# Two-layer decoder with self-attention, cross-attention, block-gated feed-forward and mixture of experts

A Trainium2 kernel in Tile, and a series of changes to it. Each change is traced through the code, then its result is given.

The kernel runs sixteen sequences of 128 tokens through two decoder layers, four sequences per group, and keeps all activations `x[g]` in SBUF until each group's result is stored at the end. TensorE does the projections, transposes, score products and expert matmuls into three two-slot PSUM pools. ScalarE and VectorE evacuate PSUM and compute softmaxes, norms and gates, and GpSimd does SBUF-only elementwise work such as residual adds. Weights rotate through the tagged slots of `wts`, and temporaries through the tags of `work` and `small`. The framework derives every wait from tile accesses and hands a slot on only when all accessors of its earlier tile have finished.

## The inputs

The reference program's inputs, by name, type and shape:

~~~text
x: float32 [16, 128, 256]
ctx_1024: float32 [16, 128, 256]
itok_Bx1xSx1_0_63: int32 [16, 1, 128, 1]
mask_BxSxS2_bf0: bool [16, 128, 128]
L0_attn_qk: float32 [256, 256]
L0_attn_ov: float32 [256, 256]
L0_xattn_Wq: float32 [256, 256]
L0_xattn_bq: float32 [256]
L0_xattn_Wk: float32 [256, 256]
L0_xattn_bk: float32 [256]
L0_xattn_Wv: float32 [256, 256]
L0_xattn_bv: float32 [256]
L0_ffn_w_router: float32 [256, 16]
L0_ffn_b_router: float32 [16]
L0_ffn_w1: float32 [1024, 256]
L0_ffn_b1: float32 [1024]
L0_ffn_w2: float32 [256, 1024]
L0_ffn_b2: float32 [256]
L1_attn_w_qkv: float32 [768, 256]
L1_attn_b_qkv: float32 [768]
L1_attn_w_o: float32 [256, 256]
L1_attn_b_o: float32 [256]
L1_xattn_ln_q_w: float32 [256]
L1_xattn_ln_q_b: float32 [256]
L1_xattn_w_q: float32 [256, 256]
L1_xattn_b_q: float32 [256]
L1_xattn_ln_k_w: float32 [256]
L1_xattn_ln_k_b: float32 [256]
L1_xattn_w_k: float32 [256, 256]
L1_xattn_b_k: float32 [256]
L1_xattn_ln_v_w: float32 [256]
L1_xattn_ln_v_b: float32 [256]
L1_xattn_w_v: float32 [256, 256]
L1_xattn_b_v: float32 [256]
L1_xattn_ln_o_w: float32 [256]
L1_xattn_ln_o_b: float32 [256]
L1_xattn_w_o: float32 [256, 256]
L1_xattn_b_o: float32 [256]
L1_ffn_gate_weight: float32 [8, 256]
L1_ffn_w_gate: float32 [8, 128, 256]
L1_ffn_w_up: float32 [8, 128, 256]
L1_ffn_w_down: float32 [8, 256, 128]
L1_ffn_ws_gate: float32 [256, 256]
L1_ffn_ws_up: float32 [256, 256]
L1_ffn_ws_down: float32 [256, 256]
~~~

## The kernel

This version passes the check below.

~~~python
from contextlib import ExitStack
import numpy as np
import concourse.bass as bass
import concourse.tile as tile
from concourse import mybir
from concourse._compat import with_exitstack
F32 = mybir.dt.float32
I32 = mybir.dt.int32
U8 = mybir.dt.uint8
AF = mybir.ActivationFunctionType
ALU = mybir.AluOpType
AX = mybir.AxisListType
B, S, D = 16, 128, 256
P = 128
DC = D // P
G = 4
NG = B // G
GT = G * S
H, HD = 16, 16
HC = P // HD
HA = HD + 1
NB, TOPB = 16, 4
BPC = P // 64
NE, TOPE = 8, 2
FLT_MAX = float(np.finfo(np.float32).max)
NEG_FILL = -10000000.0
EPS = 1e-05
C_IDENT, C_ROT, C_COSK, C_SINK, C_COSQ, C_SINQ, C_CAUSAL = (i * P for i in range(7))
C_HEADS = 7 * P
C_TRI16 = C_HEADS + HC
C_TRI8 = C_TRI16 + NB * NB
C_ALL = C_TRI8 + NE * NE
COLS = [
    ("L0_xattn_bq", 2), ("L0_xattn_bk", 2), ("L0_ffn_b1", 8), ("L1_attn_b_q", 2), ("L1_attn_b_k", 2),
    ("L1_xattn_ln_q_w", 2), ("L1_xattn_ln_q_b", 2), ("L1_xattn_ln_k_w", 2), ("L1_xattn_ln_k_b", 2),
    ("L1_xattn_ln_v_w", 2), ("L1_xattn_ln_v_b", 2), ("L1_xattn_ln_o_w", 2), ("L1_xattn_ln_o_b", 2),
    ("L1_xattn_b_q", 2), ("L1_xattn_b_k", 2),
]
ROWS = [
    ("L0_xattn_bv", D), ("L0_ffn_b2", D), ("L1_attn_b_v", D), ("L1_attn_b_o", D),
    ("L1_xattn_b_v", D), ("L1_xattn_b_o", D), ("L0_ffn_b_router", NB),
]
def _places(items):
    at, out = 0, {}
    for name, n in items:
        out[name] = (at, at + n)
        at += n
    return out, at
COL_AT, N_COLS = _places(COLS)
ROW_AT, N_ROWS = _places(ROWS)
@with_exitstack
def decoder(ctx: ExitStack, tc: tile.TileContext, a: dict, out: bass.AP):
    nc = tc.nc
    PSUM = bass.MemoryType.PSUM
    keep = ctx.enter_context(tc.tile_pool(name="keep", bufs=1))
    wts = ctx.enter_context(tc.tile_pool(name="wts", bufs=1))
    work = ctx.enter_context(tc.tile_pool(name="work", bufs=2))
    small = ctx.enter_context(tc.tile_pool(name="small", bufs=4))
    ps_big = ctx.enter_context(tc.tile_pool(name="ps_big", bufs=2, space=PSUM))
    ps_mid = ctx.enter_context(tc.tile_pool(name="ps_mid", bufs=2, space=PSUM))
    ps_out = ctx.enter_context(tc.tile_pool(name="ps_out", bufs=2, space=PSUM))
    consts = keep.tile([P, C_ALL], F32, name="consts")
    nc.sync.dma_start(consts, a["consts"])
    x = [keep.tile([P, G, D], F32, name=f"x{g}") for g in range(NG)]
    c = [keep.tile([P, G, D], F32, name=f"c{g}") for g in range(NG)]
    cols = keep.tile([P, N_COLS], F32, name="cols")
    rows = keep.tile([P, N_ROWS], F32, name="rows")
    mask_words = keep.tile([P, B, S // 4], I32, name="mask_words")
    mask = mask_words.bitcast(U8)
    cell_q = keep.tile([P, B], I32, name="cell_q")
    def load(name, n_chunks, width, tag, bufs=None):
        t = wts.tile([P, n_chunks, width], F32, tag=tag, name=name, bufs=bufs)
        nc.sync.dma_start(t, a[name])
        return t
    def load_seqs(dst, src, g):
        nc.sync.dma_start(dst[g], src[g * G : (g + 1) * G].rearrange("b s d -> s b d"))
    load_seqs(x, a["x"], 0)
    qk = load("qk", DC, D, "wa", 8)
    ov = load("ov", DC, D, "wa", 8)
    for g in range(1, NG):
        load_seqs(x, a["x"], g)
    nc.sync.dma_start(cols, a["cols"])
    nc.sync.dma_start(rows, a["rows"].partition_broadcast(P))
    nc.sync.dma_start(mask_words, a["mask"])
    for g in range(NG):
        load_seqs(c, a["ctx"], g)
    nc.sync.dma_start(cell_q, a["cell_q"])
    ident = consts[:, C_IDENT : C_IDENT + P]
    rot = consts[:, C_ROT : C_ROT + P]
    causal = consts[:, C_CAUSAL : C_CAUSAL + P]
    heads = consts[:, C_HEADS : C_HEADS + HC]
    def col(name, i):
        at = COL_AT[name][0] + i
        return cols[:, at : at + 1]
    def row(name):
        return rows[:, slice(*ROW_AT[name])]
    fill = keep.tile([P, 1], F32, name="fill")
    nc.vector.memset(fill, NEG_FILL)
    power = keep.tile([P, G], F32, name="power")
    nc.vector.memset(power, -0.5)
    def over_heads(t):
        return t.unsqueeze(1).to_broadcast([P, HC, t.shape[-1]])
    def along(t, n):
        return t.unsqueeze(2).to_broadcast([t.shape[0], t.shape[1], n])
    def normalise(src):
        mv = small.tile([P, G, 2], F32, tag="mv", name="mv")
        for j in range(G):
            st = small.tile([P, 6], F32, tag="st", name="st")
            nc.vector.bn_stats(st, src[:, j, :])
            nc.vector.bn_aggr(mv[:, j, :], st)
        rstd = small.tile([P, G], F32, tag="rstd", name="rstd")
        nc.gpsimd.tensor_scalar(rstd, mv[:, :, 1], EPS, None, ALU.add)
        nc.gpsimd.tensor_tensor(rstd, rstd, power, ALU.pow)
        xn = work.tile([P, G, D], F32, tag="xn", name="xn", bufs=3)
        for j in range(G):
            nc.vector.tensor_scalar(
                xn[:, j, :], src[:, j, :], mv[:, j, 0:1], rstd[:, j : j + 1], ALU.subtract, ALU.mult
            )
        return xn
    def transposed_psum(src):
        t = ps_big.tile([P, DC, GT], F32, tag="big", name="tps")
        for d in range(DC):
            for j in range(G):
                nc.tensor.transpose(t[:, d, j * S : (j + 1) * S], src[:, j, d * P : (d + 1) * P], ident)
        return t
    def transposed(src, tag="xnT"):
        t = transposed_psum(src)
        sb = work.tile([P, DC, GT], F32, tag=tag, name="srcT")
        nc.scalar.copy(sb, t)
        return sb
    def project_T(w, at, xT, evacuate):
        for e in range(DC):
            ps = ps_mid.tile([P, GT], F32, tag="mid", name="pj")
            for d in range(DC):
                nc.tensor.matmul(
                    ps, w[:, d, at + e * P : at + (e + 1) * P], xT[:, d, :], start=d == 0, stop=d == DC - 1
                )
            evacuate(e, ps)
    def project(w, at, xT, j):
        ps = ps_out.tile([P, D], F32, tag="out", name="pr")
        for d in range(DC):
            nc.tensor.matmul(
                ps, xT[:, d, j * S : (j + 1) * S], w[:, d, at : at + D], start=d == 0, stop=d == DC - 1
            )
        return ps
    def queries(w, at, xT, bias, scale):
        qT = work.tile([P, DC, GT], F32, tag="qkT", name="qT", bufs=3)
        project_T(
            w, at, xT,
            lambda e, ps: nc.vector.tensor_scalar(qT[:, e, :], ps, col(bias, e), scale, ALU.add, ALU.mult),
        )
        return qT
    def keys(w, at, xT, bias):
        kT = work.tile([P, DC, GT], F32, tag="qkT", name="kT", bufs=3)
        project_T(
            w, at, xT,
            lambda e, ps: nc.scalar.activation(kT[:, e, :], ps, AF.Identity, bias=col(bias, e)),
        )
        return kT
    def values(w, at, xT, bias):
        v = work.tile([P, G, H, HA], F32, tag="v", name="v")
        nc.gpsimd.memset(v[:, :, :, HD:HA], 1.0)
        for j in range(G):
            ps = project(w, at, xT, j)
            nc.vector.tensor_tensor(
                v[:, j, :, 0:HD],
                ps.rearrange("p (h e) -> p h e", e=HD),
                row(bias).rearrange("p (h e) -> p h e", e=HD),
                ALU.add,
            )
        return v
    def attention(qT, kT, v, j, masked=None, cap=None, to=None):
        o = ps_out.tile([P, H, HA], F32, tag="out", name="o")
        for e in range(DC):
            kb = work.tile([P, HC, S], F32, tag="kb", name="kb", bufs=5)
            nc.gpsimd.tensor_tensor(
                kb, over_heads(kT[:, e, j * S : (j + 1) * S]), along(heads, S), ALU.mult
            )
            s = ps_big.tile([P, HC, S], F32, tag="big", name="s")
            for n in range(2):
                nc.tensor.matmul(
                    s[:, 4 * n : 4 * n + 4, :], qT[:, e, j * S : (j + 1) * S], kb[:, 4 * n : 4 * n + 4, :],
                    start=True, stop=True,
                )
            p = work.tile([P, HC, S], F32, tag="p", name="p", bufs=3)
            if masked is not None:
                nc.vector.copy_predicated(
                    s, over_heads(masked), fill.unsqueeze(2).to_broadcast([P, HC, S])
                )
            if cap is not None:
                nc.vector.tensor_tensor(p, s, over_heads(cap), ALU.min)
                s = p
            m = small.tile([P, HC], F32, tag="m", name="m")
            nc.vector.tensor_reduce(m, s, AX.X, ALU.max)
            nc.vector.tensor_tensor(p, s, along(m, S), ALU.subtract)
            nc.scalar.activation(p, p, AF.Exp)
            pT = work.tile([P, HC, S], F32, tag="pT", name="pT")
            for n in range(2):
                t = ps_mid.tile([P, 4, S], F32, tag="mid", name="pt")
                for h in range(4):
                    nc.tensor.transpose(t[:, h, :], p[:, 4 * n + h, :], ident)
                nc.scalar.copy(pT[:, 4 * n : 4 * n + 4, :], t)
            for h in range(HC):
                nc.tensor.matmul(
                    o[:, e * HC + h, :], pT[:, h, :], v[:, j, e * HC + h, :], start=True, stop=True
                )
        r = small.tile([P, H], F32, tag="r", name="r")
        nc.vector.reciprocal(r, o[:, :, HD])
        if to is None:
            to = work.tile([P, D], F32, tag="on", name="on", bufs=3)
        nc.vector.tensor_tensor(
            to.rearrange("p (h e) -> p h e", e=HD), o[:, :, 0:HD], along(r, HD), ALU.mult
        )
        return to
    def top_k(scores, n, k, tri_at):
        tri = consts[:, tri_at : tri_at + n * n].rearrange("p (e f) -> p e f", f=n)
        shape = [P, G, n, n]
        other = scores.unsqueeze(2).to_broadcast(shape)
        own = scores.unsqueeze(3).to_broadcast(shape)
        gt = work.tile(shape, F32, tag="p", name="gt", bufs=3)
        eq = work.tile(shape, F32, tag="p", name="eq", bufs=3)
        nc.vector.tensor_tensor(gt, other, own, ALU.is_gt)
        nc.vector.tensor_tensor(eq, other, own, ALU.is_equal)
        nc.gpsimd.tensor_tensor(eq, eq, tri.unsqueeze(1).to_broadcast(shape), ALU.mult)
        nc.gpsimd.tensor_tensor(gt, gt, eq, ALU.add)
        rank = small.tile([P, G, n], F32, tag=f"rank{n}", name="rank")
        nc.vector.tensor_reduce(rank, gt, AX.X, ALU.add)
        sel = small.tile([P, G, n], F32, tag=f"sel{n}", name="sel")
        nc.vector.tensor_scalar(sel, rank, float(k), None, ALU.is_lt)
        return sel
    def per_token_T(t, n):
        ps = ps_mid.tile([n, GT], F32, tag="mid", name="ptt")
        for j in range(G):
            nc.tensor.matmul(ps[:, j * S : (j + 1) * S], t[:, j, :], ident, start=True, stop=True)
        sb = small.tile([n, GT], F32, tag="ptT", name="ptT", bufs=1)
        nc.scalar.copy(sb, ps)
        return sb
    def router(w, xT, n):
        ps = ps_out.tile([P, G, n], F32, tag="out", name="rt")
        for j in range(G):
            for d in range(DC):
                nc.tensor.matmul(
                    ps[:, j, :], xT[:, d, j * S : (j + 1) * S], w[:, d, :], start=d == 0, stop=d == DC - 1
                )
        return ps
    w_q0 = load("L0_q", DC, D, "wa", 8)
    w_k0 = load("L0_k", DC, D, "wa", 8)
    w_v0 = load("L0_v", DC, D, "wa", 8)
    for g in range(NG):
        xn = normalise(x[g])
        xT = transposed(xn)
        qT = work.tile([P, DC, GT], F32, tag="qkT", name="qT0", bufs=3)
        project_T(qk, 0, xT, lambda e, ps: nc.scalar.mul(qT[:, e, :], ps, 0.0625))
        for j in range(G):
            js = slice(j * S, (j + 1) * S)
            v = work.tile([P, D], F32, tag="on", name="v1", bufs=3)
            nc.scalar.copy(v, project(ov, 0, xT, j))
            s = ps_mid.tile([P, S], F32, tag="mid", name="s0")
            for d in range(DC):
                nc.tensor.matmul(s, qT[:, d, js], xT[:, d, js], start=d == 0, stop=d == DC - 1)
            p = work.tile([P, S], F32, tag="p0", name="p0")
            nc.vector.tensor_tensor(p, s, causal, ALU.min)
            m = small.tile([P, 1], F32, tag="m0", name="m0")
            nc.vector.tensor_reduce(m, p, AX.X, ALU.max, negate=True)
            total = small.tile([P, 1], F32, tag="total", name="total")
            nc.scalar.activation(p, p, AF.Exp, bias=m, accum_out=total)
            t = ps_mid.tile([P, S], F32, tag="mid", name="pt0")
            nc.tensor.transpose(t, p, ident)
            pT = work.tile([P, S], F32, tag="pT0", name="pT0")
            nc.scalar.copy(pT, t)
            o = ps_out.tile([P, D], F32, tag="out", name="o0")
            nc.tensor.matmul(o, pT, v, start=True, stop=True)
            r = small.tile([P, 1], F32, tag="r0", name="r0")
            nc.vector.reciprocal(r, total)
            nc.vector.scalar_tensor_tensor(x[g][:, j, :], o, r, x[g][:, j, :], ALU.mult, ALU.add)
    w1 = load("L0_w1", DC, 4 * D, "f1")
    w2 = load("L0_w2", 8, D, "f2")
    w_r0 = load("L0_router", DC, NB, "r0")
    for g in range(NG):
        cT = transposed(c[g], tag="cT")
        kT = keys(w_k0, 0, cT, "L0_xattn_bk")
        v = values(w_v0, 0, cT, "L0_xattn_bv")
        xT = transposed(normalise(x[g]))
        qT = queries(w_q0, 0, xT, "L0_xattn_bq", 0.25)
        for j in range(G):
            on = attention(qT, kT, v, j, masked=mask[:, g * G + j, :])
            nc.gpsimd.tensor_tensor(x[g][:, j, :], x[g][:, j, :], on, ALU.add)
    w_qkv = load("L1_qkv", DC, 3 * D, "w3")
    blocks = wts.tile([NB, NB, P // BPC], F32, tag="f3", name="blocks")
    nc.vector.tensor_copy(blocks, along(ident[0:NB, 0:NB], P // BPC))
    w_o1 = load("L1_o", DC, D, "wa", 8)
    for g in range(NG):
        xT = transposed(normalise(x[g]))
        rt = router(w_r0, xT, NB)
        pr = small.tile([P, G, NB], F32, tag="pr", name="pr")
        nc.vector.tensor_tensor(
            pr, rt, row("L0_ffn_b_router").unsqueeze(1).to_broadcast([P, G, NB]), ALU.add
        )
        m = small.tile([P, G], F32, tag="mr", name="mr")
        nc.vector.tensor_reduce(m, pr, AX.X, ALU.max)
        nc.vector.tensor_tensor(pr, pr, along(m, NB), ALU.subtract)
        nc.scalar.activation(pr, pr, AF.Exp)
        nc.vector.tensor_reduce(m, pr, AX.X, ALU.add)
        nc.vector.reciprocal(m, m)
        nc.vector.tensor_tensor(pr, pr, along(m, NB), ALU.mult)
        selT = per_token_T(top_k(pr, NB, TOPB, C_TRI16), NB)
        for j in range(G):
            nc.gpsimd.tensor_tensor(x[g][:, j, :], x[g][:, j, :], row("L0_ffn_b2"), ALU.add)
        hm = []
        for f in range(8):
            if f % 2 == 0:
                hm.append(work.tile([P, 2, GT], F32, tag="kb", name="hm", bufs=5))
            hp = ps_big.tile([P, 2, GT], F32, tag="big", name="hp")
            for d in range(DC):
                nc.tensor.matmul(
                    hp[:, 0, :], w1[:, d, f * P : (f + 1) * P], xT[:, d, :], start=d == 0, stop=d == DC - 1
                )
            nc.tensor.matmul(
                hp[:, 1, :],
                blocks[:, f * BPC : (f + 1) * BPC, :].rearrange("k e r -> k (e r)"),
                selT, start=True, stop=True,
            )
            hr = work.tile([P, GT], F32, tag="tmp", name="hr", bufs=3)
            nc.scalar.activation(hr, hp[:, 0, :], AF.Relu, bias=col("L0_ffn_b1", f))
            nc.vector.tensor_tensor(hm[-1][:, f % 2, :], hp[:, 1, :], hr, ALU.mult)
        for j in range(G):
            y = ps_out.tile([P, D], F32, tag="out", name="y0")
            for f in range(8):
                nc.tensor.matmul(
                    y, hm[f // 2][:, f % 2, j * S : (j + 1) * S], w2[:, f, :], start=f == 0, stop=f == 7
                )
            nc.vector.tensor_tensor(x[g][:, j, :], x[g][:, j, :], y, ALU.add)
    w_q2 = load("L1_xq", DC, D, "wa", 8)
    w_k2 = load("L1_xk", DC, D, "wa", 8)
    w_v2 = load("L1_xv", DC, D, "wa", 8)
    w_o2 = load("L1_xo", DC, D, "wa", 8)
    w_gate = load("L1_gate", DC, NE * P, "f1")
    w_up = load("L1_up", DC, NE * P, "f2")
    w_down = load("L1_down", NE, D, "f3")
    w_r1 = load("L1_router", DC, NE, "r1")
    def output_projection(on, w, g, j, gain=None, bias=None):
        t = ps_mid.tile([P, DC, S], F32, tag="mid", name="ot")
        for d in range(DC):
            nc.tensor.transpose(t[:, d, :], on[:, d * P : (d + 1) * P], ident)
        oT = work.tile([P, DC, S], F32, tag="oT", name="oT")
        if gain is None:
            nc.scalar.copy(oT, t)
        else:
            for d in range(DC):
                nc.scalar.activation(
                    oT[:, d, :], t[:, d, :], AF.Identity, bias=col(bias, d), scale=col(gain, d)
                )
        y = project(w, 0, oT, 0)
        nc.vector.tensor_tensor(x[g][:, j, :], x[g][:, j, :], y, ALU.add)
    for g in range(NG):
        xn = normalise(x[g])
        xT = transposed(xn)
        qT = queries(w_qkv, 0, xT, "L1_attn_b_q", 0.0625)
        kT = keys(w_qkv, D, xT, "L1_attn_b_k")
        v = values(w_qkv, 2 * D, xT, "L1_attn_b_v")
        for j in range(G):
            nc.gpsimd.tensor_tensor(xn[:, j, :], xn[:, j, :], row("L1_attn_b_o"), ALU.add)
            nc.gpsimd.tensor_tensor(x[g][:, j, :], x[g][:, j, :], xn[:, j, :], ALU.add)
        for j in range(G):
            on = attention(qT, kT, v, j)
            output_projection(on, w_o1, g, j)
    def rotate(t, cos_at, sin_at):
        over = lambda at: consts[:, at : at + P].unsqueeze(1).to_broadcast([P, G, S])
        for e in range(DC):
            ps = ps_mid.tile([P, G, S], F32, tag="mid", name="rps")
            nc.tensor.matmul(ps, rot, t[:, e, :], start=True, stop=True)
            rs = work.tile([P, G, S], F32, tag="tmp", name="rs", bufs=3)
            nc.vector.tensor_tensor(rs, ps, over(sin_at), ALU.mult)
            te = t[:, e, :].rearrange("p (g s) -> p g s", s=S)
            nc.gpsimd.tensor_tensor(te, te, over(cos_at), ALU.mult)
            nc.gpsimd.tensor_tensor(te, te, rs, ALU.add)
    for g in range(NG):
        ct = transposed_psum(normalise(c[g]))
        kin = work.tile([P, DC, GT], F32, tag="cT", name="kin")
        vin = work.tile([P, DC, GT], F32, tag="cT", name="vin")
        for d in range(DC):
            for dst, n in ((kin, "k"), (vin, "v")):
                nc.scalar.activation(
                    dst[:, d, :], ct[:, d, :], AF.Identity,
                    bias=col(f"L1_xattn_ln_{n}_b", d), scale=col(f"L1_xattn_ln_{n}_w", d),
                )
        kT = keys(w_k2, 0, kin, "L1_xattn_b_k")
        rotate(kT, C_COSK, C_SINK)
        v = values(w_v2, 0, vin, "L1_xattn_b_v")
        qt = transposed_psum(normalise(normalise(x[g])))
        qin = work.tile([P, DC, GT], F32, tag="xnT", name="qin")
        for d in range(DC):
            nc.scalar.activation(
                qin[:, d, :], qt[:, d, :], AF.Identity,
                bias=col("L1_xattn_ln_q_b", d), scale=col("L1_xattn_ln_q_w", d),
            )
        qT = queries(w_q2, 0, qin, "L1_xattn_b_q", 0.25)
        rotate(qT, C_COSQ, C_SINQ)
        cell_k = work.tile([P, GT], I32, tag="cell_k", name="cell_k", bufs=1)
        nc.sync.dma_start(cell_k, a["cell_k"][:, g * GT : (g + 1) * GT].partition_broadcast(P))
        on = work.tile([P, G, D], F32, tag="xn", name="on4", bufs=3)
        for j in range(G):
            b = g * G + j
            cap = work.tile([P, S], F32, tag="cap", name="cap")
            nc.vector.tensor_scalar(
                cap, cell_k[:, j * S : (j + 1) * S], cell_q[:, b : b + 1], -0.5, ALU.is_equal, ALU.add
            )
            nc.vector.scalar_tensor_tensor(cap, cap, FLT_MAX, causal, ALU.mult, ALU.min)
            attention(qT, kT, v, j, cap=cap, to=on[:, j, :])
            nc.gpsimd.tensor_tensor(x[g][:, j, :], x[g][:, j, :], row("L1_xattn_b_o"), ALU.add)
        onn = normalise(on)
        for j in range(G):
            output_projection(onn[:, j, :], w_o2, g, j, "L1_xattn_ln_o_w", "L1_xattn_ln_o_b")
    w_shared = load("L1_shared", DC, 3 * D, "w3")
    experts = keep.tile([NE, NE, P], F32, name="experts")
    nc.vector.tensor_copy(experts, along(ident[0:NE, 0:NE], P))
    for g in range(NG):
        xT = transposed(normalise(x[g]))
        rt = router(w_r1, xT, NE)
        sc = small.tile([P, G, NE], F32, tag="sc", name="sc")
        nc.scalar.activation(sc, rt, AF.Sigmoid)
        sel = top_k(sc, NE, TOPE, C_TRI8)
        nc.vector.tensor_tensor(sel, sel, sc, ALU.mult)
        den = small.tile([P, G], F32, tag="den", name="den")
        nc.vector.tensor_reduce(den, sel, AX.X, ALU.add)
        nc.vector.tensor_scalar(den, den, 1e-20, None, ALU.add)
        nc.vector.reciprocal(den, den)
        nc.vector.tensor_tensor(sel, sel, along(den, NE), ALU.mult)
        nc.vector.tensor_scalar(sel, sel, 2.5, None, ALU.mult)
        wT = per_token_T(sel, NE)
        hm = []
        for f in range(NE + DC):
            if f % 2 == 0:
                hm.append(work.tile([P, 2, GT], F32, tag="kb", name="hm1", bufs=5))
            if f < NE:
                pair = (w_gate, f * P), (w_up, f * P)
            else:
                pair = (w_shared, (f - NE) * P), (w_shared, D + (f - NE) * P)
            gu = ps_big.tile([P, 2, GT], F32, tag="big", name="gu")
            for n, (w, at) in enumerate(pair):
                for d in range(DC):
                    nc.tensor.matmul(
                        gu[:, n, :], w[:, d, at : at + P], xT[:, d, :], start=d == 0, stop=d == DC - 1
                    )
            h = hm[-1][:, f % 2, :]
            sg = work.tile([P, GT], F32, tag="tmp", name="sg", bufs=3)
            nc.scalar.activation(sg, gu[:, 0, :], AF.Sigmoid)
            nc.vector.tensor_tensor(sg, gu[:, 0, :], sg, ALU.mult)
            nc.vector.tensor_tensor(h, gu[:, 1, :], sg, ALU.mult)
            if f < NE:
                wb = ps_mid.tile([P, GT], F32, tag="mid", name="wb")
                nc.tensor.matmul(wb, experts[:, f, :], wT, start=True, stop=True)
                nc.vector.tensor_tensor(h, wb, h, ALU.mult)
        for j in range(G):
            y = ps_out.tile([P, D], F32, tag="out", name="y1")
            for f in range(NE + DC):
                down = w_down[:, f, :] if f < NE else w_shared[:, f - NE, 2 * D :]
                nc.tensor.matmul(
                    y, hm[f // 2][:, f % 2, j * S : (j + 1) * S], down, start=f == 0, stop=f == NE + DC - 1
                )
            nc.vector.tensor_tensor(x[g][:, j, :], x[g][:, j, :], y, ALU.add)
        nc.sync.dma_start(out[g * G : (g + 1) * G].rearrange("b s d -> s b d"), x[g])
def _constants():
    t = np.zeros((P, C_ALL), np.float32)
    t[:, C_IDENT : C_IDENT + P] = np.eye(P)
    for i in range(0, P, 2):
        t[i + 1, C_ROT + i] = -1.0
        t[i, C_ROT + i + 1] = 1.0
    inv = (1.0 / np.float32(10000.0) ** (np.arange(0, HD, 2, dtype=np.float32) / np.float32(HD))).astype(np.float32)
    inv = np.tile(np.repeat(inv, 2), HC)[:, None]
    at = np.arange(S, dtype=np.float32)[None, :]
    for cos_at, sin_at, pos in ((C_COSK, C_SINK, at), (C_COSQ, C_SINQ, at - np.float32(64))):
        angle = (pos * inv).astype(np.float32).astype(np.float64)
        t[:, cos_at : cos_at + S] = np.cos(angle)
        t[:, sin_at : sin_at + S] = np.sin(angle)
    t[:, C_CAUSAL : C_CAUSAL + S] = np.where(np.tril(np.ones((S, S), bool)), FLT_MAX, -FLT_MAX)
    t[:, C_HEADS : C_HEADS + HC] = np.arange(P)[:, None] // HD == np.arange(HC)[None, :]
    for n, at in ((NB, C_TRI16), (NE, C_TRI8)):
        t[:, at : at + n * n] = np.tril(np.ones((n, n)), -1).reshape(1, n * n)
    return t
def _layout(i):
    def chunks(w):
        w = np.asarray(w)
        return np.ascontiguousarray(w.reshape(-1, P, w.shape[1]).transpose(1, 0, 2))
    def chunks_T(w):
        return chunks(np.asarray(w).T)
    b_qkv = np.asarray(i["L1_attn_b_qkv"])
    flat = dict(i, L1_attn_b_q=b_qkv[:D], L1_attn_b_k=b_qkv[D : 2 * D], L1_attn_b_v=b_qkv[2 * D :])
    cell = np.asarray(i["itok_Bx1xSx1_0_63"]).reshape(B, S)
    down = np.asarray(i["L1_ffn_w_down"])
    return {
        "consts": _constants(),
        "x": np.ascontiguousarray(i["x"]),
        "ctx": np.ascontiguousarray(i["ctx_1024"]),
        "mask": np.ascontiguousarray(np.asarray(i["mask_BxSxS2_bf0"]).transpose(1, 0, 2)).view(np.int32),
        "cell_q": np.ascontiguousarray(cell.T),
        "cell_k": np.ascontiguousarray(cell.reshape(1, B * S)),
        "cols": np.concatenate([np.asarray(flat[n]).reshape(-1, P).T for n, _ in COLS], 1),
        "rows": np.concatenate([np.asarray(flat[n]).reshape(1, -1) for n, _ in ROWS], 1),
        "qk": chunks(i["L0_attn_qk"]),
        "ov": chunks(i["L0_attn_ov"]),
        "L0_q": chunks_T(i["L0_xattn_Wq"]),
        "L0_k": chunks_T(i["L0_xattn_Wk"]),
        "L0_v": chunks_T(i["L0_xattn_Wv"]),
        "L0_router": chunks(i["L0_ffn_w_router"]),
        "L0_w1": chunks_T(i["L0_ffn_w1"]),
        "L0_w2": chunks_T(i["L0_ffn_w2"]),
        "L1_qkv": chunks_T(i["L1_attn_w_qkv"]),
        "L1_o": chunks_T(i["L1_attn_w_o"]),
        "L1_xq": chunks_T(i["L1_xattn_w_q"]),
        "L1_xk": chunks_T(i["L1_xattn_w_k"]),
        "L1_xv": chunks_T(i["L1_xattn_w_v"]),
        "L1_xo": chunks_T(i["L1_xattn_w_o"]),
        "L1_router": chunks_T(i["L1_ffn_gate_weight"]),
        "L1_gate": chunks_T(np.asarray(i["L1_ffn_w_gate"]).reshape(NE * P, D)),
        "L1_up": chunks_T(np.asarray(i["L1_ffn_w_up"]).reshape(NE * P, D)),
        "L1_down": np.ascontiguousarray(down.transpose(2, 0, 1)),
        "L1_shared": np.concatenate([chunks_T(i[f"L1_ffn_ws_{n}"]) for n in ("gate", "up", "down")], 2),
    }
def kernel(**inputs):
    import concourse.bacc as bacc
    from concourse.bass_utils import run_bass_kernel_spmd
    nc = bacc.Bacc("TRN2", target_bir_lowering=False, num_devices=1)
    arrays, aps = {}, {}
    for name, v in _layout(inputs).items():
        arrays[f"in_{name}"] = v
        aps[name] = nc.dram_tensor(f"in_{name}", v.shape, mybir.dt.from_np(v.dtype), kind="ExternalInput").ap()
    out = nc.dram_tensor("out_x", (B, S, D), F32, kind="ExternalOutput").ap()
    with tile.TileContext(nc) as tc:
        decoder(tc, aps, out)
    r = run_bass_kernel_spmd(nc, [arrays], core_ids=[0])
    return r.results[0]["out_x"]
~~~

## The check

Each version is built for the chip and then run in the instruction-level simulator with its race detector on. The run must end, and the outputs must be finite and agree with the reference within bounds. A version can fail by a data race (a PSUM bank conflict among them), a semaphore race, a deadlock, NaN or inf, wrong values, a read of memory that it has not written, or a refusal by the build. The simulator fills memory that was never written with NaN and refuses most reads of bytes that still belong to an earlier tile. Tile gives a tile its slot at its first write; tiles of one tag take their slots in the order in which the code first writes them, while other ready work may be reordered; a deadlock over slots is found when the kernel is built.

## Change 1, to the kernel above

~~~diff
--- before.py
+++ after.py
@@ -65,8 +65,7 @@
     c = [keep.tile([P, G, D], F32, name=f"c{g}") for g in range(NG)]
     cols = keep.tile([P, N_COLS], F32, name="cols")
     rows = keep.tile([P, N_ROWS], F32, name="rows")
-    mask_words = keep.tile([P, B, S // 4], I32, name="mask_words")
-    mask = mask_words.bitcast(U8)
+    mask = keep.tile([P, B, S], U8, name="mask")
     cell_q = keep.tile([P, B], I32, name="cell_q")
     def load(name, n_chunks, width, tag, bufs=None):
         t = wts.tile([P, n_chunks, width], F32, tag=tag, name=name, bufs=bufs)
@@ -81,7 +80,7 @@
         load_seqs(x, a["x"], g)
     nc.sync.dma_start(cols, a["cols"])
     nc.sync.dma_start(rows, a["rows"].partition_broadcast(P))
-    nc.sync.dma_start(mask_words, a["mask"])
+    nc.sync.dma_start(mask, a["mask"])
     for g in range(NG):
         load_seqs(c, a["ctx"], g)
     nc.sync.dma_start(cell_q, a["cell_q"])
@@ -169,7 +168,7 @@
                 ALU.add,
             )
         return v
-    def attention(qT, kT, v, j, masked=None, cap=None, to=None):
+    def attention(qT, kT, v, j, masked=None, cap=None):
         o = ps_out.tile([P, H, HA], F32, tag="out", name="o")
         for e in range(DC):
             kb = work.tile([P, HC, S], F32, tag="kb", name="kb", bufs=5)
@@ -206,12 +205,9 @@
                 )
         r = small.tile([P, H], F32, tag="r", name="r")
         nc.vector.reciprocal(r, o[:, :, HD])
-        if to is None:
-            to = work.tile([P, D], F32, tag="on", name="on", bufs=3)
-        nc.vector.tensor_tensor(
-            to.rearrange("p (h e) -> p h e", e=HD), o[:, :, 0:HD], along(r, HD), ALU.mult
-        )
-        return to
+        on = work.tile([P, H, HD], F32, tag="on", name="on", bufs=3)
+        nc.vector.tensor_tensor(on, o[:, :, 0:HD], along(r, HD), ALU.mult)
+        return on
     def top_k(scores, n, k, tri_at):
         tri = consts[:, tri_at : tri_at + n * n].rearrange("p (e f) -> p e f", f=n)
         shape = [P, G, n, n]
@@ -253,7 +249,7 @@
         project_T(qk, 0, xT, lambda e, ps: nc.scalar.mul(qT[:, e, :], ps, 0.0625))
         for j in range(G):
             js = slice(j * S, (j + 1) * S)
-            v = work.tile([P, D], F32, tag="on", name="v1", bufs=3)
+            v = work.tile([P, D], F32, tag="v1", name="v1")
             nc.scalar.copy(v, project(ov, 0, xT, j))
             s = ps_mid.tile([P, S], F32, tag="mid", name="s0")
             for d in range(DC):
@@ -284,7 +280,9 @@
         qT = queries(w_q0, 0, xT, "L0_xattn_bq", 0.25)
         for j in range(G):
             on = attention(qT, kT, v, j, masked=mask[:, g * G + j, :])
-            nc.gpsimd.tensor_tensor(x[g][:, j, :], x[g][:, j, :], on, ALU.add)
+            nc.gpsimd.tensor_tensor(
+                x[g][:, j, :], x[g][:, j, :], on.rearrange("p h e -> p (h e)"), ALU.add
+            )
     w_qkv = load("L1_qkv", DC, 3 * D, "w3")
     blocks = wts.tile([NB, NB, P // BPC], F32, tag="f3", name="blocks")
     nc.vector.tensor_copy(blocks, along(ident[0:NB, 0:NB], P // BPC))
@@ -363,7 +361,7 @@
             nc.gpsimd.tensor_tensor(x[g][:, j, :], x[g][:, j, :], xn[:, j, :], ALU.add)
         for j in range(G):
             on = attention(qT, kT, v, j)
-            output_projection(on, w_o1, g, j)
+            output_projection(on.rearrange("p h e -> p (h e)"), w_o1, g, j)
     def rotate(t, cos_at, sin_at):
         over = lambda at: consts[:, at : at + P].unsqueeze(1).to_broadcast([P, G, S])
         for e in range(DC):
@@ -406,14 +404,13 @@
                 cap, cell_k[:, j * S : (j + 1) * S], cell_q[:, b : b + 1], -0.5, ALU.is_equal, ALU.add
             )
             nc.vector.scalar_tensor_tensor(cap, cap, FLT_MAX, causal, ALU.mult, ALU.min)
-            attention(qT, kT, v, j, cap=cap, to=on[:, j, :])
+            o = attention(qT, kT, v, j, cap=cap)
             nc.gpsimd.tensor_tensor(x[g][:, j, :], x[g][:, j, :], row("L1_xattn_b_o"), ALU.add)
+            nc.gpsimd.tensor_copy(on[:, j, :], o.rearrange("p h e -> p (h e)"))
         onn = normalise(on)
         for j in range(G):
             output_projection(onn[:, j, :], w_o2, g, j, "L1_xattn_ln_o_w", "L1_xattn_ln_o_b")
     w_shared = load("L1_shared", DC, 3 * D, "w3")
-    experts = keep.tile([NE, NE, P], F32, name="experts")
-    nc.vector.tensor_copy(experts, along(ident[0:NE, 0:NE], P))
     for g in range(NG):
         xT = transposed(normalise(x[g]))
         rt = router(w_r1, xT, NE)
@@ -449,7 +446,7 @@
             nc.vector.tensor_tensor(h, gu[:, 1, :], sg, ALU.mult)
             if f < NE:
                 wb = ps_mid.tile([P, GT], F32, tag="mid", name="wb")
-                nc.tensor.matmul(wb, experts[:, f, :], wT, start=True, stop=True)
+                nc.tensor.matmul(wb, ident[0:NE, f : f + 1].to_broadcast([NE, P]), wT, start=True, stop=True)
                 nc.vector.tensor_tensor(h, wb, h, ALU.mult)
         for j in range(G):
             y = ps_out.tile([P, D], F32, tag="out", name="y1")
@@ -492,7 +489,7 @@
         "consts": _constants(),
         "x": np.ascontiguousarray(i["x"]),
         "ctx": np.ascontiguousarray(i["ctx_1024"]),
-        "mask": np.ascontiguousarray(np.asarray(i["mask_BxSxS2_bf0"]).transpose(1, 0, 2)).view(np.int32),
+        "mask": np.ascontiguousarray(np.asarray(i["mask_BxSxS2_bf0"]).transpose(1, 0, 2)).view(np.uint8),
         "cell_q": np.ascontiguousarray(cell.T),
         "cell_k": np.ascontiguousarray(cell.reshape(1, B * S)),
         "cols": np.concatenate([np.asarray(flat[n]).reshape(-1, P).T for n, _ in COLS], 1),
~~~

The change loads `mask` as bytes, gives `v1` its own tag, makes `attention` return its own tile, which is copied into `on4`, and replaces `experts` by a broadcast column of `ident`. Two things are to be checked: whether `ident[0:NE, f : f + 1].to_broadcast([NE, P])` as stationary operand puts row `f` of `wT` on all partitions, and whether each `on[:, j, :]` is completely copied before `normalise(on)` reads it.

The new stationary operand reads partitions 0 to 7 of column `f` of `ident`, repeated by a zero step over 128 columns, so `lhsT[k, m]` is 1 where k equals `f` and 0 elsewhere, for every m. By the Trainium skill ("TensorE: Matmul & The Clock Gate") a matmul computes `lhsT.T @ rhs`. The sum over eight k therefore leaves `wT[f, t]` on all 128 partitions of `wb`.

VectorE writes all 16 × 16 = 256 columns of the tile that `attention` returns, and one GpSimd `tensor_copy` per `j` moves them into `on[:, j, :]`. `normalise(on)` reads `src[:, j, :]` on VectorE. The framework tracks each read after write on `on4` and emits the wait, so every slice is complete when it is read. With three `on` slots, the fourth tile's write waits for the first tile's copy.

`v1` has one writer, `nc.scalar.copy`, and one reader, the matmul into `o0`, which frees its slot. `mask` still holds 2048 bytes per partition. Dropping `experts` frees 4 KiB and `v1` takes 2, so the SBUF pools total 205.6875 KiB of about 208.

Verdict: it passes the check.

Result: the version passed the check.

## Change 2, on top of change 1

~~~diff
--- before.py
+++ after.py
@@ -228,7 +228,7 @@
         ps = ps_mid.tile([n, GT], F32, tag="mid", name="ptt")
         for j in range(G):
             nc.tensor.matmul(ps[:, j * S : (j + 1) * S], t[:, j, :], ident, start=True, stop=True)
-        sb = small.tile([n, GT], F32, tag="ptT", name="ptT", bufs=1)
+        sb = small.tile([n, GT], F32, tag="ptT", name="ptT", bufs=2)
         nc.scalar.copy(sb, ps)
         return sb
     def router(w, xT, n):
~~~

The change gives the `ptT` tag in `per_token_T` two slots in place of one, leaving the copy from `ps` and its readers as they were. Two things are to be checked: whether the per-partition total of all SBUF pools, with the `v1` tag and a second `ptT` slot and without `experts`, stays within usable SBUF, and whether each `ptT` slot is rewritten only after its matmul readers finish.

`keep` has no `experts` in the version it starts from, so per partition it holds 45.125 KiB: `x` and `c` 32, `rows` 6.0625, `consts` 4.78125, `mask` 2 and 0.28125 of small tiles. `wts` holds 46.1875: `wa` 16, three 8 KiB tags, `w3` 6, the routers 0.1875. `work` holds 106.5, including two 1 KiB `v1` slots. That is 197.8125 KiB ahead of `small`. One `ptT` slot is 512 × 4 = 2048 bytes, so `small` grows from 7.875 to 9.875. The sum is 207.6875 KiB, the same as in the kernel above, which builds, and within the about 208 that 224 less 16 of descriptor scratch leave.

`nc.scalar.copy(sb, ps)` writes each `ptT` tile whole, `n` partitions by 512 columns. Eight matmuls read it: those into `hp[:, 1, :]` for `selT`, those into `wb` for `wT`. Eight tiles alternate over two slots, and a tile's release depends on all of its accessors. The third copy therefore waits until the first tile's eight matmuls are finished. Those matmuls need only that tile, `blocks` or `ident`, and PSUM slots that the evacuations of earlier tiles free, so no circle forms and no slot is overwritten early.

Verdict: it passes the check.

Result: the version passed the check.

## Change 3, to the kernel above

~~~diff
--- before.py
+++ after.py
@@ -253,7 +253,7 @@
         project_T(qk, 0, xT, lambda e, ps: nc.scalar.mul(qT[:, e, :], ps, 0.0625))
         for j in range(G):
             js = slice(j * S, (j + 1) * S)
-            v = work.tile([P, D], F32, tag="on", name="v1", bufs=3)
+            v = work.tile([P, D], F32, tag="v1", name="v1")
             nc.scalar.copy(v, project(ov, 0, xT, j))
             s = ps_mid.tile([P, S], F32, tag="mid", name="s0")
             for d in range(DC):
~~~

The change moves the first layer's `v1` tile from the three-slot `on` tag to a new `v1` tag with the `work` pool's default of two slots. Two things are to be checked: whether each `v1` slot is rewritten only after the matmul into `o0` has read it, and whether the per-partition total of all SBUF pools, with the `v1` slots beside the three `on` slots, stays within usable SBUF.

`nc.scalar.copy(v, project(ov, 0, xT, j))` writes each `v1` tile, and `nc.tensor.matmul(o, pT, v, start=True, stop=True)` is its only reader. Four groups of four `j` make sixteen tiles on two slots. A release depends on all accessors, so the third copy waits for the first tile's matmul into `o0`. That matmul needs its own `pT` and `v` but no later `v1`, so reuse is ordered and closes no circle.

One `v1` slot is 256 × 4 = 1024 bytes, and the new tag adds two. The `on` tag keeps its three slots, because `attention` still allocates from it. `work` therefore grows from 104.5 to 106.5 KiB. `keep` takes 49.125, of which `x` and `c` are 32 and `experts` 4. `wts` takes 46.1875, of which `wa` is 16 and `f1`, `f2` and `f3` are 24.

Together that is 201.8125 KiB. The Trainium skill ("SBUF — State Buffer") puts usable space at about 208, so some 6.2 KiB remain for `small`. Its tags need 7.875, including 2 for `ptT`. The pool cannot be placed, and the build refuses.

Verdict: the build refuses it.

Result: the version was refused by the build.

~~~text
ValueError: Not enough space for pool "small" with 7.875 kb per partition, max_allocated=0 in MemoryType.SB. There was 6.03125 kb per partition left
  Pool allocated at kernel.py:58
  line 530, in kernel: decoder(tc, aps, out)
~~~
